# A change to a kernel

A Trainium2 kernel in raw Bass. Each change is traced through the code before it is run; then its result is given, and at the end why.

## The inputs

From the reference program:

~~~python
kernel_name = 'mk_sandwich_d1_jaxref_r2_46a774'
_drawn_inputs = setup_inputs
def setup_inputs(seed: int=0):
    np.random.seed(seed)
    _w = jnp.asarray
    def _L0_attn_setup():
        import jax, jax.numpy as jnp
        import numpy as np
        from jax import lax
        B, T, D, H = (4, 2048, 512, 16)
        d = D // H
        key = jax.random.key(seed)
        k0, k1, k2, k3, k4 = jax.random.split(key, 5)
        s = 1.0 / np.sqrt(D)
        x = jax.random.normal(k0, (B, T, D), dtype=jnp.float32)
        Wv = jax.random.normal(k1, (D, D), dtype=jnp.float32) * s
        Wo = jax.random.normal(k2, (D, D), dtype=jnp.float32) * s
        Wg = jax.random.normal(k3, (H, D), dtype=jnp.float32) * s
        Wb = jax.random.normal(k4, (H, D), dtype=jnp.float32) * s
        return {'x': x, 'Wv': Wv, 'Wo': Wo, 'Wg': Wg, 'Wb': Wb}
    _L0_attn_in = _L0_attn_setup()
    def _L0_ffn_setup():
        import jax, jax.numpy as jnp
        import numpy as np
        LN_EPS = 0.001
        EPS = 1e-05
        QB = 128.0
        def ste_round(x):
            return x + jax.lax.stop_gradient(jnp.round(x) - x)
        key = jax.random.key(seed)
        k1, k2 = jax.random.split(key)
        x = jax.random.normal(k1, (4, 4096, 512), dtype=jnp.float32)
        weight = jax.random.normal(k2, (512, 512), dtype=jnp.float32) * 0.02
        ln_gamma = jnp.ones((512,), dtype=jnp.float32)
        ln_beta = jnp.zeros((512,), dtype=jnp.float32)
        return {'x': x, 'weight': weight, 'ln_gamma': ln_gamma, 'ln_beta': ln_beta}
    _L0_ffn_in = _L0_ffn_setup()
    _d = {'L0_attn_x': _L0_attn_in['x'], 'L0_attn_Wv': _L0_attn_in['Wv'], 'L0_attn_Wo': _L0_attn_in['Wo'], 'L0_attn_Wg': _L0_attn_in['Wg'], 'L0_attn_Wb': _L0_attn_in['Wb'], 'L0_ffn_weight': _L0_ffn_in['weight'], 'L0_ffn_ln_gamma': _L0_ffn_in['ln_gamma'], 'L0_ffn_ln_beta': _L0_ffn_in['ln_beta']}
    _x0 = _d['L0_attn_x']
    _d['L0_attn_x'] = jax.random.normal(jax.random.fold_in(jax.random.key(seed), 1), (4, 4096, 512), dtype=_x0.dtype)
    del _x0
    return _d
def setup_inputs(seed=0):
    import zlib
    import numpy as np
    out = dict(_drawn_inputs(seed))
    spreads = {'L0_ffn_ln_gamma': (1.0, 0.2), 'L0_ffn_ln_beta': (0.0, 0.1)}
    factors = {}
    for name, (base, spread) in spreads.items():
        noise = np.random.default_rng([zlib.crc32(name.encode()), seed]).standard_normal(out[name].shape)
        drawn = base * np.exp(spread * noise) if base else spread * noise
        out[name] = jnp.asarray(drawn.astype(out[name].dtype))
    for name, factor in factors.items():
        out[name] = (out[name] * factor).astype(out[name].dtype)
    return out
~~~

## The kernel

This version passes the check below. Parts that the changes do not touch are left out, as marked.

~~~python
from contextlib import ExitStack
import concourse.bass as bass
from concourse import mybir
ALU = mybir.AluOpType
ACT = mybir.ActivationFunctionType
AX_X = mybir.AxisListType.X
F32 = mybir.dt.float32
F16 = mybir.dt.float16
I32 = mybir.dt.int32
RMAX = bass.bass_isa.ReduceOp.max
RADD = bass.bass_isa.ReduceOp.add
P = 128
B, T, D, H = 4, 4096, 512, 16
HD = D // H
C = P // B
KB = D // P
NT = T // C
BODY = 8
HALF = C // 2
LN_EPS = 1e-5
FFN_LN_EPS = 1e-3
QB, Q_EPS = 128.0, 1e-5
NORM2_MIN = 1e-24
LN_SHIFT = 40
G = 4
NG = NT // G
PARTS3 = ((0, 0), (0, 1), (1, 0))
def setup(nc, io, k):
    with ExitStack() as ctx:
        def sb(name, shape, dt=F32):
            return ctx.enter_context(nc.sbuf_tensor(name, shape, dt))
        def sem(name):
            return ctx.enter_context(nc.semaphore(name))
# ... lines 34 to 48 left out
        banks = [ctx.enter_context(nc.psum_tensor(f"sbank{i}", [P, D], F32)) for i in range(2)]
# ... lines 50 to 58 left out
        def _(sp):
            for n, src in (("v", io["Wv"]), ("o", io["Wo"]), ("f", io["Wf"])):
                sp.dma_start(raw[n][:, :, :], src.rearrange("(k p) n -> p k n", p=P)).then_inc(loaded[n], 16)
            sp.dma_start(raw_g[0:H, :], io["Wb"]).then_inc(loaded["g"], 16)
            sp.dma_start(raw_g[H:2 * H, :], io["Wg"]).then_inc(loaded["g"], 16)
            sp.dma_start(gb_rows[0:KB, :], io["gamma"].rearrange("(k p) -> k p", p=P)).then_inc(loaded["rows"], 16)
            sp.dma_start(gb_rows[KB:2 * KB, :], io["beta"].rearrange("(k p) -> k p", p=P)).then_inc(loaded["rows"], 16)
            for dst, src in ((k["gamma_bc"], io["gamma"]), (k["beta_bc"], io["beta"])):
                sp.dma_start(dst[:, :], src.rearrange("(a n) -> a n", a=1).to_broadcast([P, D])).then_inc(loaded["bc"], 16)
            sp.wait_ge(loaded["bc"], 32)
# ... lines 69 to 173 left out
LAG_LOAD = 12
LAG_STATS = 11
LAG_VAR = 10
LAG_XHAT = 9
LAG_TURN = 9
LAG_NORM = 8
LAG_V = 7
LAG_GRAM = 6
LAG_OUT = -1
LAG_Y = -2
LAG_RES = -3
LAG_STATS2 = -4
LAG_Z = -5
LAG_XN = -6
LAG_MAX = -7
FIRST, LAST = -LAG_LOAD, NT - 1 - LAG_MAX
def attention(nc, io, k):
    with ExitStack() as ctx:
        def sb(name, shape, dt=F32):
            return ctx.enter_context(nc.sbuf_tensor(name, shape, dt))
        def bank(name):
            return ctx.enter_context(nc.psum_tensor(name, [P, D], F32))
        def sem(name):
            return ctx.enter_context(nc.semaphore(name))
        x_in = sb("x_in", [P, 4, D])
        x_res = sb("x_res", [P, 4, D])
# ... lines 200 to 214 left out
        g_exp = sb("g_exp", [P, 2, 2 * H])
        g_den = sb("g_den", [P, 2 * H])
        gates = sb("gates", [P, 8, 2 * H])
        gate = sb("gate", [P, 8, H])
        key = sb("key", [P, 2, D])
        key_t = sb("key_t", [P, 8, H, C])
        key_b = sb("key_b", [P, 8, D])
        b_mask = sb("b_mask", [P, 2, H, C])
        m_t = sb("m_t", [P, 2, H, C])
        sys = sb("sys", [P, 2, C, C])
        prod = sb("prod", [P, 2, HALF * HALF])
        t_t = sb("t_t", [P, 2, 2, H, C])
        rhs = sb("rhs", [P, 2, D])
        err = sb("err", [P, 2, D])
        state = sb("state", [P, 2, D])
        pred = sb("pred", [P, D])
        o_g = sb("o_g", [P, 2, D])
        ot = sb("ot", [P, 2, 2, KB, P], F16)
        y_sum = sb("y_sum", [P, 2])
        y_mean = sb("y_mean", [P, 4, 2])
        y_var = sb("y_var", [P, 2])
        y_sc = sb("y_sc", [P, 2, 4])
        y_n = sb("y_n", [P, 2, D])
        x1 = sb("x1", [P, 4, D])
        z_sum = sb("z_sum", [P, 2])
        z_mean = sb("z_mean", [P, 4, 2])
        z_var = sb("z_var", [P, 2])
        z_sc = sb("z_sc", [P, 2, 5])
        z = sb("z", [P, 2, D])
        xn_g = sb("xn_g", [P, D])
        xn = sb("xn", [P, 2, D])
        ps_xt, ps_ot, ps_v, ps_g = bank("ps_xt"), bank("ps_ot"), bank("ps_v"), bank("ps_g")
        ps_gram, ps_chain, ps_s, ps_y = bank("ps_gram"), bank("ps_chain"), bank("ps_s"), bank("ps_y")
        x_loaded = [sem(f"x_loaded{i}") for i in range(4)]
        res_loaded = [sem(f"res_loaded{i}") for i in range(4)]
        x1_stored = [sem(f"x1_stored{i}") for i in range(4)]
        gate_done = [sem(f"gate_done{i}") for i in range(8)]
        elim_prod = [sem(f"elim_prod{i}") for i in range(2)]
        elim_done = [sem(f"elim_done{i}") for i in range(2)]
        names = """first_gate ln_sums ln_mean ln_var ln_veps ln_rstd ln_scale xhat_done sq_done xt_psum xt_hi xt_lo
            ss_sum ss_done ln_done rn0_done rn_sq rn_half rn_done v_psum g_psum v_done gexp_done gden_done gates_done gate_moved
            key_done keyt_done keyb_done bmask_done gram_psum mt_done
            sys_done diag_done tt_done
            pred_psum rhs_done err_psum err_done s_psum state_done
            pred_done o_done ot_psum ot_hi ot_lo y_psum
            y_sums y_mean y_var y_veps y_rstd y_scale yn_done x1_done
            z_sums z_mean z_var z_gain z_veps z_rstd z_scale z_done z_kept xng_done xn_done max_done""".split()
        s = {n: sem(n) for n in names}
        def spread(a):
            return a.unsqueeze(2).to_broadcast([P, H, HD])
        def heads(a):
            return a.rearrange("p (h e) -> p h e", h=H)
        def on(base, step, lag):
            n = times(base, BODY, step + lag)
            return n, (step + lag) % BODY, not isinstance(n, int) or 0 <= n < NT
        def upto(count):
            return min(count, NT) if isinstance(count, int) else count
        def times(base, many, more):
            return more if base is None else base * many + more
        def wait(eng, semaphore, count):
            if not isinstance(count, int) or count > 0:
                eng.wait_ge(semaphore, count)
        def quads(base, step, lag):
            return times(base, BODY // 4, (step + lag) // 4)
        def eights(base, step, lag):
            return times(base, BODY // 8, (step + lag) // 8)
        def run(eng, step):
            turns = (NT - LAG_LOAD) // BODY
            for j in range(FIRST, BODY):
                step(None, j)
            with eng.Fori(1, turns) as base:
                for i in range(BODY):
                    step(base, i)
            for j in range(turns * BODY, LAST + 1):
                step(None, j)
        def later(l, part):
            def at(ring):
                return xt[:, ring % 4, part, :, :].rearrange("p k (b t) -> p k b t", b=B)
            return (at(l + 3)[:, :, :, C - 1:C], at(l)[:, :, :, 0:C - 1],
                    ps_xt[:, :].rearrange("p (k b t) -> p k b t", k=KB, b=B))
        block = ctx.enter_context(nc.Block())
        def rows(t, base, step, lag):
            return t[:, bass.ds(times(base, BODY * C, (step + lag) * C), C), :]
        def tile(t, ring):
            return t[:, ring, :]
        @block.sync
        def _(sp):
            def step(base, j):
                n, l, live = on(base, j, LAG_LOAD)
                if live:
                    wait(sp, s["xhat_done"], n - 3)
                    wait(sp, s["sq_done"], n - 3)
                    wait(sp, s["ln_sums"], n - 3)
                    sp.dma_start(tile(x_in, l % 4), rows(io["x"], base, j, LAG_LOAD)).then_inc(x_loaded[l % 4], 16)
                n, l, live = on(base, j, LAG_GRAM)
                if live:
                    wait(sp, s["gates_done"], n + 1)
                    sp.dma_start(gate[1:P, l, :], gates[0:P - 1, l, H:2 * H]).then_inc(s["gate_moved"], 16)
                    wait(sp, s["gate_moved"], n * 16 + 16)
                    if isinstance(n, int) and n == 0:
                        sp.wait_ge(s["first_gate"], 1)
                    sp.dma_start(gate[0:P:C, l, :], gates[C - 1:P:C, (l - 1) % 8, H:2 * H]).then_inc(gate_done[l], 16)
                n, l, live = on(base, j, 0)
                if live:
                    wait(sp, s["x1_done"], n - 3)
                    sp.dma_start(tile(x_res, l % 4), rows(io["x"], base, j, 0)).then_inc(res_loaded[l % 4], 16)
                n, l, live = on(base, j, LAG_STATS2)
                if live:
                    wait(sp, s["x1_done"], n + 1)
                    sp.dma_start(k["x1_dram"][bass.ds(n, 1), :, :].rearrange("a p d -> (a p) d"),
                                 x1[:, l % 4, :]).then_inc(x1_stored[l % 4], 16)
# ... lines 326 to 329 left out
        def _(pool):
            pool.memset(state[:, 0, :], 0.0).then_inc(s["state_done"], 1)
            pool.memset(gates[:, BODY - 1, :], 0.0).then_inc(s["first_gate"], 1)
            def step(base, j):
# ... lines 334 to 362 left out
                if live:
                    wait(pool, s["gates_done"], n + 1)
                    wait(pool, s["mt_done"], n - 1)
                    wait(pool, s["s_psum"], n - 7)
                    beta = gates[:, l, 0:H]
                    pool.tensor_tensor(b_mask[:, l % 2, :, :], spread(beta),
                                       k["neg_mask"][:, :].unsqueeze(1).to_broadcast([P, H, C]), ALU.mult).then_inc(s["bmask_done"], 1)
                    pool.tensor_tensor(heads(key_b[:, l, :]), heads(key[:, l % 2, :]), spread(beta),
                                       ALU.mult).then_inc(s["keyb_done"], 1)
                n, l, live = on(base, j, LAG_RES)
                if live:
                    wait(pool, s["y_var"], n + 1)
                    wait(pool, s["yn_done"], n - 1)
                    sc = y_sc[:, l % 2, :]
                    pool.tensor_tensor(sc[:, 2:3], y_var[:, l % 2:l % 2 + 1], k["attn_eps"][:, :], ALU.add).then_inc(s["y_veps"], 1)
                    wait(pool, s["y_veps"], n + 1)
                    pool.tensor_tensor(sc[:, 0:1], sc[:, 2:3], k["neg_half"][:, :], ALU.pow).then_inc(s["y_rstd"], 1)
                    wait(pool, s["y_rstd"], n + 1)
                    pool.tensor_tensor(sc[:, 1:2], y_mean[:, l % 4, 0:1], sc[:, 0:1], ALU.mult).then_inc(s["y_scale"], 1)
                n, l, live = on(base, j, LAG_V)
                if live:
                    wait(pool, s["rn_done"], n + 1)
                    wait(pool, s["keyt_done"], n - 1)
                    wait(pool, s["keyb_done"], n - 1)
                    pool.tensor_tensor(heads(key[:, l % 2, :]), heads(x_hat[:, l % 4, :]), spread(rn[:, l % 2, :]),
                                       ALU.mult).then_inc(s["key_done"], 1)
                n, l, live = on(base, j, LAG_Z)
                if live:
                    wait(pool, s["z_var"], n + 1)
                    wait(pool, s["z_done"], n - 1)
                    sc = z_sc[:, l % 2, :]
                    pool.tensor_tensor(sc[:, 2:3], z_var[:, l % 2:l % 2 + 1], k["z_gain"][:, :], ALU.mult).then_inc(s["z_gain"], 1)
                    wait(pool, s["z_gain"], n + 1)
                    pool.tensor_tensor(sc[:, 3:4], sc[:, 2:3], k["z_eps"][:, :], ALU.add).then_inc(s["z_veps"], 1)
                    wait(pool, s["z_veps"], n + 1)
                    pool.tensor_tensor(sc[:, 0:1], sc[:, 3:4], k["neg_half"][:, :], ALU.pow).then_inc(s["z_rstd"], 1)
                    wait(pool, s["z_rstd"], n + 1)
                    pool.tensor_tensor(sc[:, 1:2], z_mean[:, l % 4, 0:1], sc[:, 0:1], ALU.mult).then_inc(s["z_scale"], 1)
                    wait(pool, s["z_scale"], n + 1)
                    pool.tensor_copy(k["z_scale"][:, bass.ds(n * 2, 2)], sc[:, 0:2]).then_inc(s["z_kept"], 1)
                n, l, live = on(base, j, LAG_XN)
                if live:
                    wait(pool, s["z_done"], n + 1)
                    wait(pool, s["xn_done"], n)
                    pool.tensor_tensor(xn_g[:, :], z[:, l % 2, :], k["gamma_bc"][:, :], ALU.mult).then_inc(s["xng_done"], 1)
                    wait(pool, s["xng_done"], n + 1)
                    wait(pool, s["max_done"], n - 1)
                    pool.tensor_tensor(xn[:, l % 2, :], xn_g[:, :], k["beta_bc"][:, :], ALU.add).then_inc(s["xn_done"], 1)
                n, l, live = on(base, j, LAG_RES)
                if live:
                    wait(pool, s["yn_done"], n + 1)
                    pool.wait_ge(res_loaded[l % 4], quads(base, j, LAG_RES) * 16 + 16)
                    if not isinstance(n, int) or n >= 4:
                        pool.wait_ge(x1_stored[l % 4], quads(base, j, LAG_RES) * 16)
                    wait(pool, s["z_done"], n - 3)
                    pool.tensor_tensor(x1[:, l % 4, :], y_n[:, l % 2, :], x_res[:, l % 4, :], ALU.add).then_inc(s["x1_done"], 1)
                n, l, live = on(base, j, 0)
                if live:
                    wait(pool, s["err_done"], n + 1)
                    wait(pool, s["o_done"], n)
                    pool.tensor_tensor(pred[:, :], val[:, l, :], err[:, l % 2, :], ALU.subtract).then_inc(s["pred_done"], 1)
                    wait(pool, s["pred_done"], n + 1)
# ... lines 425 to 430 left out
        def _(act):
            def step(base, j):
                n, l, live = on(base, j, LAG_RES)
                if live:
                    wait(act, s["y_psum"], n + 1)
                    wait(act, s["y_sums"], n)
                    wait(act, s["y_mean"], n - 1)
                    nc.scalar.activation(unread["y", "sum"][:, :], ps_y[:, :], ACT.Copy,
                                         accum_out=y_sum[:, l % 2:l % 2 + 1]).then_inc(s["y_sums"], 1)
                n, l, live = on(base, j, LAG_STATS2)
                if live:
# ... lines 442 to 475 left out
                if live:
                    wait(act, s["ln_scale"], n + 1)
                    act.wait_ge(x_loaded[l % 4], quads(base, j, LAG_XHAT) * 16 + 16)
                    wait(act, s["xt_psum"], n - 3)
                    wait(act, s["key_done"], n - 3)
                    sc = ln_sc[:, l % 2, :]
                    nc.scalar.activation(x_hat[:, l % 4, :], x_in[:, l % 4, :], ACT.Identity,
                                         scale=sc[:, 0:1], bias=sc[:, 1:2]).then_inc(s["xhat_done"], 1)
                    wait(act, s["ss_sum"], n - 1)
                    nc.scalar.activation(x_sq[:, l % 2, :], x_in[:, l % 4, :], ACT.Square,
                                         scale=sc[:, 0:1], bias=sc[:, 1:2]).then_inc(s["sq_done"], 1)
                n, l, live = on(base, j, LAG_NORM)
                if live:
                    wait(act, s["ss_done"], n + 1)
                    wait(act, s["rn0_done"], n)
                    nc.scalar.activation(ss_ln[:, :], ss[:, l % 2, :], ACT.Ln, scale=float(2 ** LN_SHIFT)).then_inc(s["ln_done"], 1)
                    wait(act, s["ln_done"], n + 1)
                    wait(act, s["rn_done"], n - 1)
                    nc.scalar.activation(rn0[:, l % 2, :], ss_ln[:, :], ACT.Exp, scale=-0.5,
                                         bias=k["rn_bias"][:, 0:1]).then_inc(s["rn0_done"], 1)
                n, l, live = on(base, j, LAG_RES)
                if live:
                    wait(act, s["y_scale"], n + 1)
                    wait(act, s["x1_done"], n - 1)
                    sc = y_sc[:, l % 2, :]
                    nc.scalar.activation(y_n[:, l % 2, :], ps_y[:, :], ACT.Identity,
                                         scale=sc[:, 0:1], bias=sc[:, 1:2]).then_inc(s["yn_done"], 1)
                n, l, live = on(base, j, LAG_Z)
                if live:
                    wait(act, s["z_scale"], n + 1)
                    wait(act, s["xng_done"], n - 1)
                    wait(act, s["x1_done"], n + 1)
                    sc = z_sc[:, l % 2, :]
                    nc.scalar.activation(z[:, l % 2, :], x1[:, l % 4, :], ACT.Identity,
                                         scale=sc[:, 0:1], bias=sc[:, 1:2]).then_inc(s["z_done"], 1)
                n, l, live = on(base, j, LAG_V)
                if live:
                    wait(act, s["v_psum"], n + 1)
                    wait(act, s["o_done"], n - 7)
                    wait(act, s["rhs_done"], n - 7)
                    nc.scalar.activation(val[:, l, :], ps_v[:, :], ACT.Copy).then_inc(s["v_done"], 1)
                n, l, live = on(base, j, 0)
                if live:
# ... lines 519 to 549 left out
        def _(dve):
            def pair(base, j, ahead):
                q = j // 2 + ahead
                return times(base, BODY // 2, q), base is not None or 0 <= q < NT // 2, q % 2, times(base, BODY // 4, q // 2)
            def systems(base, j):
                q, live, r, _ = pair(base, j, 2)
                if live and j % 2 == 0:
                    wait(dve, s["mt_done"], q * 2 + 2)
                    wait(dve, s["tt_done"], q - 1)
                    dve.transpose(sys[:, r, :, :], m_t[:, :, :, :].rearrange("p a h i -> p i (a h)")).then_inc(s["sys_done"], 1)
            def diagonal(base, j):
                q, live, r, _ = pair(base, j, 2)
                if live and j % 2 == 0:
                    dve.wait_ge(s["sys_done"], q + 1)
                    flat = sys[:, r, :, :].rearrange("p i k -> p (i k)")
                    dve.memset(flat[:, 0:C * C:C + 1], 1.0).then_inc(s["diag_done"], 1)
            def solve(base, j, part):
                lo, hi = (1, 8) if j % 2 == 0 else (8, HALF)
                mine = range(lo + (hi - lo) * part // 3, lo + (hi - lo) * (part + 1) // 3)
                for c in mine:
                    old, young = (pair(base, j, 1), c + HALF - 1), (pair(base, j, 2), c)
                    for (q, live, r, before), c in (old, young):
                        if not live:
                            continue
                        shape = [P, C - 1 - c, c]
                        tmp = prod[:, r, 0:(C - 1 - c) * c].rearrange("p (i k) -> p i k", k=c)
                        if c == 1:
                            dve.wait_ge(s["diag_done"], q + 1)
                        else:
                            dve.wait_ge(elim_done[r], before * (C - 2) + (c - 1))
                        dve.tensor_tensor(tmp, sys[:, r, c + 1:C, c:c + 1].to_broadcast(shape),
                                          sys[:, r, c:c + 1, 0:c].to_broadcast(shape), ALU.mult).then_inc(elim_prod[r], 1)
                    for (q, live, r, before), c in (old, young):
                        if not live:
                            continue
                        dst = sys[:, r, c + 1:C, 0:c]
                        tmp = prod[:, r, 0:(C - 1 - c) * c].rearrange("p (i k) -> p i k", k=c)
                        dve.wait_ge(elim_prod[r], before * (C - 2) + c)
                        dve.tensor_tensor(dst, dst, tmp, ALU.add).then_inc(elim_done[r], 1)
            def solved(base, j):
                q, live, r, before = pair(base, j, 1)
                if live and j % 2 == 1:
                    dve.wait_ge(elim_done[r], before * (C - 2) + (C - 2))
                    wait(dve, s["err_psum"], q * 2 - 2)
                    dve.transpose(t_t[:, r, :, :, :].rearrange("p a h i -> p i (a h)"), sys[:, r, :, :]).then_inc(s["tt_done"], 1)
            def step(base, j):
                n, l, live = on(base, j, LAG_GRAM)
                if live:
                    wait(dve, s["key_done"], n + 1)
                    wait(dve, s["pred_psum"], n - 7)
                    wait(dve, s["gram_psum"], n - 7)
                    dve.transpose(key_t[:, l, :, :], heads(key[:, l % 2, :])).then_inc(s["keyt_done"], 1)
                n, l, live = on(base, j, 0)
                if live:
                    wait(dve, s["pred_psum"], n + 1)
                    wait(dve, s["v_done"], n + 1)
                    wait(dve, s["err_psum"], n - 1)
                    dve.tensor_tensor(rhs[:, l % 2, :], val[:, l, :], ps_chain[:, :], ALU.subtract).then_inc(s["rhs_done"], 1)
# ... lines 608 to 617 left out
                if k_live:
                    wait(dve, s["sq_done"], m + 1)
                    wait(dve, s["ss_done"], m)
                    dve.tensor_reduce(ss_raw[:, :], heads(x_sq[:, k_l % 2, :]), AX_X, ALU.add).then_inc(s["ss_sum"], 1)
                if live:
                    wait(dve, s["rn_sq"], n + 1)
# ... lines 624 to 626 left out
                if k_live:
                    wait(dve, s["ss_sum"], m + 1)
                    wait(dve, s["ln_done"], m - 1)
                    wait(dve, s["rn_half"], m - 1)
                    dve.tensor_scalar(ss[:, k_l % 2, :], ss_raw[:, :], NORM2_MIN, None, ALU.max).then_inc(s["ss_done"], 1)
                if live:
                    wait(dve, s["rn_half"], n + 1)
                    wait(dve, s["key_done"], n - 1)
                    dve.scalar_tensor_tensor(out=rn[:, l % 2, :], in0=t[:, 1, :], scalar=1.5, in1=y,
                                             op0=ALU.add, op1=ALU.mult).then_inc(s["rn_done"], 1)
                solve(base, j, 1)
                o, o_l, o_live = on(base, j, LAG_OUT)
                if o_live:
                    wait(dve, s["ot_hi"], o + 1)
                    wait(dve, s["y_psum"], o - 1)
                    dve.tensor_tensor(ot[:, o_l % 2, 1, :, :].rearrange("p k t -> p (k t)"), ps_ot[:, :],
                                      ot[:, o_l % 2, 0, :, :].rearrange("p k t -> p (k t)"), ALU.subtract).then_inc(s["ot_lo"], 1)
                n, l, live = on(base, j, LAG_TURN)
                if live:
                    wait(dve, s["xt_hi"], n + 1)
                    wait(dve, s["g_psum"], n - 3)
                    (last_hi, most_hi, src), (last, most, _) = later(l, 0), later(l, 1)
                    dve.tensor_tensor(last, src[:, :, :, 0:1], last_hi, ALU.subtract)
                    dve.tensor_tensor(most, src[:, :, :, 1:C], most_hi, ALU.subtract).then_inc(s["xt_lo"], 1)
                n, l, live = on(base, j, LAG_V)
                if live:
                    wait(dve, s["gexp_done"], n + 1)
                    wait(dve, s["gates_done"], n)
                    dve.tensor_scalar(g_den[:, :], g_exp[:, l % 2, :], 1.0, None, ALU.add).then_inc(s["gden_done"], 1)
                m, m_l, m_live = on(base, j, LAG_GRAM)
                if m_live:
                    wait(dve, s["gram_psum"], m + 1)
                    wait(dve, s["bmask_done"], m + 1)
                    wait(dve, s["sys_done"], times(base, BODY // 2, (j + LAG_GRAM) // 2))
                    flat = m_t[:, m_l % 2, :, :].rearrange("p h i -> p (h i)")
                    dve.tensor_tensor(flat, ps_gram[:, :], b_mask[:, m_l % 2, :, :].rearrange("p h i -> p (h i)"),
                                      ALU.mult).then_inc(s["mt_done"], 1)
                if live:
                    wait(dve, s["gden_done"], n + 1)
                    wait(dve, gate_done[(l + 1) % 8], eights(base, j, LAG_V + 1) * 16)
                    wait(dve, s["keyb_done"], n - 7)
                    wait(dve, s["o_done"], n - 7)
                    dve.reciprocal(gates[:, l, :], g_den[:, :]).then_inc(s["gates_done"], 1)
                solve(base, j, 2)
                n, l, live = on(base, j, LAG_MAX)
                if live:
                    wait(dve, s["xn_done"], n + 1)
                    dve.tensor_reduce(k["row_max"][:, bass.ds(n, 1)], xn[:, l % 2, :], AX_X, ALU.max,
                                      apply_absolute_value=True).then_inc(s["max_done"], 1)
                solved(base, j)
            run(dve, step)
        @block.tensor
        def _(pe):
            def blocks():
                for h in range(H):
                    for b in range(B):
                        yield h, slice(C * b, C * b + C), slice(HD * h, HD * h + HD)
            def chain_ready(base, j):
                n, l, live = on(base, j, 0)
                if live:
                    wait(pe, s["state_done"], n + 1)
                    wait(pe, s["keyt_done"], n + 1)
            def error_ready(base, j):
                n, l, live = on(base, j, 0)
                if live:
                    wait(pe, s["tt_done"], times(base, BODY // 2, j // 2 + 1))
                    wait(pe, s["rhs_done"], n + 1)
            def gram_ready(base, j):
                n, l, live = on(base, j, LAG_GRAM)
                if live:
                    wait(pe, s["mt_done"], n)
                    wait(pe, s["keyt_done"], n + 1)
            def update_ready(base, j):
                n, l, live = on(base, j, 0)
                if live:
                    wait(pe, s["keyb_done"], n + 1)
                    wait(pe, s["err_done"], n + 1)
            def project(out, lhs, weights, steps):
                for i in steps:
                    kb, (a, w) = i // 3, PARTS3[i % 3]
                    last = pe.matmul(out, lhs[:, a, kb, :], weights[:, w, kb, :], start=(i == 0), stop=(i == 3 * KB - 1))
                return last
            WHOLE = 3 * KB
            PART = WHOLE // 2
            def step(base, j):
# ... lines 712 to 727 left out
                if live:
                    for h, q, e in blocks():
                        last = pe.matmul(ps_gram[q, e], key_t[q, l, h, :], key_t[q, l, h, :], start=True, stop=True)
                    last.then_inc(s["gram_psum"], 1)
                if v_live:
                    project(ps_v[:, :], xt[:, v_l % 4], k["wv"], range(PART, WHOLE - 1))
                error_ready(base, j)
                if v_live:
                    project(ps_v[:, :], xt[:, v_l % 4], k["wv"], range(WHOLE - 1, WHOLE)).then_inc(s["v_psum"], 1)
                n, l, live = on(base, j, 0)
                if live:
# ... lines 739 to 744 left out
                    wait(pe, s["o_done"], n + 1)
                    for kb in range(KB):
                        last = pe.transpose(ps_ot[:, P * kb:P * kb + P], o_g[:, l % 2, P * kb:P * kb + P], k["ident"][:, :])
                    last.then_inc(s["ot_psum"], 1)
                n, l, live = on(base, j, LAG_TURN)
                if live:
                    wait(pe, s["xt_lo"], n)
                    wait(pe, s["xhat_done"], n + 1)
                    for kb in range(KB):
                        last = pe.transpose(ps_xt[:, P * kb:P * kb + P], x_hat[:, l % 4, P * kb:P * kb + P], k["ident"][:, :])
                    last.then_inc(s["xt_psum"], 1)
                if v_live:
                    wait(pe, s["gexp_done"], v)
                    project(ps_g[:, 0:2 * H], xt[:, v_l % 4], k["wgb"], range(WHOLE)).then_inc(s["g_psum"], 1)
                y, y_l, y_live = on(base, j, LAG_Y)
                if y_live:
                    wait(pe, s["yn_done"], y)
                    wait(pe, s["ot_lo"], y + 1)
                    project(ps_y[:, :], ot[:, y_l % 2], k["wo"], range(PART - 1))
                update_ready(base, j)
                if y_live:
                    project(ps_y[:, :], ot[:, y_l % 2], k["wo"], range(PART - 1, PART))
                n, l, live = on(base, j, 0)
# ... lines 768 to 772 left out
                if y_live:
                    project(ps_y[:, :], ot[:, y_l % 2], k["wo"], range(PART, WHOLE - 1))
                    chain_ready(base, j + 1)
                    project(ps_y[:, :], ot[:, y_l % 2], k["wo"], range(WHOLE - 1, WHOLE)).then_inc(s["y_psum"], 1)
            run(pe, step)
FLAG_LOAD = 5
FLAG_Z = 3
FLAG_T = 2
FLAG_CLIP = 1
FBODY = 8
def feed_forward(nc, io, k):
    with ExitStack() as ctx:
        def sb(name, shape, dt=F32):
            return ctx.enter_context(nc.sbuf_tensor(name, shape, dt))
        def sem(name):
            return ctx.enter_context(nc.semaphore(name))
# ... lines 789 to 797 left out
        x1 = sb("f_x1", [P, FBODY, G, D])
        sc = sb("f_sc", [P, 2, G, 2])
# ... lines 800 to 810 left out
        ps_z = [ctx.enter_context(nc.psum_tensor(f"ps_z{i}", [P, G * P], F32)) for i in range(KB)]
        ps_f = [ctx.enter_context(nc.psum_tensor(f"ps_f{i}", [P, D], F32)) for i in range(G)]
# ... lines 813 to 817 left out
        def run(eng, step):
            for j in range(-FLAG_LOAD, FBODY):
                step(None, j)
            with eng.Fori(1, NG // FBODY - 1) as base:
                for i in range(FBODY):
                    step(base, i)
            for j in range(NG - FBODY, NG + 1):
                step(None, j)
        def on(base, step, lag):
            g = step + lag if base is None else base * FBODY + (step + lag)
            return g, (step + lag) % FBODY, not isinstance(g, int) or 0 <= g < NG
        def wait(eng, semaphore, count):
            if not isinstance(count, int) or count > 0:
                eng.wait_ge(semaphore, count)
# ... lines 832 to 834 left out
            def step(base, j):
                g, r, live = on(base, j, FLAG_LOAD)
                if live:
                    wait(sp, s["f_res"], (g - (FBODY - 1)) * G)
                    sp.dma_start(x1[:, r, :, :], k["x1_dram"][bass.ds(g * G, G), :, :].rearrange("g p d -> p g d"))\
                      .then_inc(loaded[r], 16)
                g, r, live = on(base, j, -1)
                if live:
                    sp.wait_ge(s["f_res"], g * G + G)
                    for b in range(B):
                        dst = io["out"][b, bass.ds(g * G * C, G * C), :].rearrange("(g t) d -> t g d", g=G)
                        sp.dma_start(dst, res[C * b:C * b + C, r % 2, :, :]).then_inc(stored[r % 2], 16)
# ... lines 847 to 875 left out
            def step(base, j):
                half(base, j, -1, 1)
                half(base, j, 0, 0)
# ... lines 879 to 882 left out
            def inputs(base, j, blocks):
                g, r, live = on(base, j, FLAG_T)
                for kb in blocks if live else ():
                    act.wait_ge(s["f_zt"], g * KB + (kb + 1))
                    if kb == 0:
                        wait(act, s["f_clip"], g)
                    nc.scalar.activation(u[:, kb, :], ps_z[kb][:, :], ACT.Identity, scale=gb[:, kb:kb + 1],
                                         bias=gb[:, KB + kb:KB + kb + 1]).then_inc(s["f_u"], 1)
            def outputs(base, j, lag, q):
                g, r, live = on(base, j, lag)
                for i in (2 * q, 2 * q + 1) if live else ():
                    if i == 2 * q:
                        act.wait_ge(s["f_ysc"], g * 2 + (q + 1))
                    wait(act, s["f_res"], (g - 1) * G + (i + 1))
                    nc.scalar.activation(yn[:, i, :], ps_f[i][:, :], ACT.Identity, scale=ysc[:, r % 2, i, 0:1],
                                         bias=ysc[:, r % 2, i, 1:2]).then_inc(s["f_yn"], 1)
            def step(base, j):
                outputs(base, j, -1, 1)
                g, r, live = on(base, j, FLAG_CLIP)
                if live:
                    act.wait_ge(s["f_clip"], g + 1)
                    wait(act, s["f_y"], (g - 1) * G)
                    nc.scalar.activation(xq[:, r % 2, 0, :, :], uc[:, :, :], ACT.Copy).then_inc(s["f_hi"], 1)
                inputs(base, j, (0, 1))
                outputs(base, j, 0, 0)
                inputs(base, j, (2, 3))
# ... lines 909 to 911 left out
            dve.tensor_reduce(top[:, :], k["row_max"][:, :], AX_X, ALU.max).then_inc(s["f_rowtop"], 1)
# ... lines 913 to 925 left out
            def sums(base, j, lag, i):
                g, r, live = on(base, j, lag)
                if live:
                    dve.wait_ge(s["f_y"], g * G + (i + 1))
                    wait(dve, s["f_ysc"], g * 2 - 2)
                    wait(dve, s["f_stats"], (g - 1) * G + (i + 1))
                    dve.bn_stats(raw[:, i, :], ps_f[i][:, :]).then_inc(s["f_sums"], 1)
            def summed(base, j, lag, i):
                g, r, live = on(base, j, lag)
                if live:
                    dve.wait_ge(s["f_sums"], g * G + (i + 1))
            def stats(base, j, lag, i):
                g, r, live = on(base, j, lag)
                if live:
                    dve.bn_aggr(mv[:, r % 2, i, :], raw[:, i, :]).then_inc(s["f_stats"], 1)
            def norm(base, j, tiles):
                g, r, live = on(base, j, FLAG_Z)
                for i in tiles if live else ():
                    if i == 0:
                        dve.wait_ge(loaded[r], (g - r) * (16 // FBODY) + 16)
                        wait(dve, s["f_zt"], (g - 1) * KB)
                        dve.wait_ge(s["f_sc"], g + 1)
                    dve.tensor_scalar(z[:, r % 2, i, :], x1[:, r, i, :], sc[:, r % 2, i, 0:1], sc[:, r % 2, i, 1:2],
                                      ALU.mult, ALU.add).then_inc(s["f_z"], 1)
            def step(base, j):
                sums(base, j, -1, 3)
                summed(base, j, -1, 3)
                g, r, live = on(base, j, FLAG_Z)
                if live:
                    wait(dve, s["f_z"], (g - 1) * G)
                    dve.tensor_copy(sc[:, r % 2, :, :].rearrange("p g c -> p (g c)"),
                                    k["z_scale"][:, bass.ds(g * (2 * G), 2 * G)]).then_inc(s["f_sc"], 1)
                stats(base, j, -1, 2)
                stats(base, j, -1, 3)
                g, r, live = on(base, j, FLAG_CLIP)
                if live:
                    dve.wait_ge(s["f_u"], g * KB + KB)
                    wait(dve, s["f_lo"], g)
                    wait(dve, s["f_hi"], g)
                    dve.tensor_scalar(uc[:, :, :], u[:, :, :], QB - Q_EPS, -(QB - Q_EPS), ALU.min, ALU.max).then_inc(s["f_clip"], 1)
                sums(base, j, 0, 0)
                norm(base, j, (0, 1, 2))
                sums(base, j, 0, 1)
                summed(base, j, 0, 1)
                norm(base, j, (3,))
                stats(base, j, 0, 0)
                stats(base, j, 0, 1)
                if live:
                    dve.wait_ge(s["f_hi"], g + 1)
                    wait(dve, s["f_y"], (g - 1) * G)
                    dve.tensor_tensor(xq[:, r % 2, 1, :, :], uc[:, :, :], xq[:, r % 2, 0, :, :], ALU.subtract).then_inc(s["f_lo"], 1)
                sums(base, j, 0, 2)
# ... lines 978 to 980 left out
            def turn(base, j, kb):
                g, r, live = on(base, j, FLAG_T)
                if live:
                    if kb == 0:
                        pe.wait_ge(s["f_z"], g * G + G)
                    wait(pe, s["f_u"], (g - 1) * KB + (kb + 1))
                    for i in range(G):
                        last = pe.transpose(ps_z[kb][:, P * i:P * i + P], z[:, r % 2, i, P * kb:P * kb + P], k["ident"][:, :])
                    last.then_inc(s["f_zt"], 1)
            def step(base, j):
                g, r, live = on(base, j, 0)
                for i in range(G):
                    if live:
                        if i == 0:
                            pe.wait_ge(s["f_lo"], g + 1)
                        wait(pe, s["f_yn"], (g - 1) * G + (i + 1))
                        for m in range(2 * KB):
                            kb, a = m // 2, m % 2
                            last = pe.matmul(ps_f[i][:, :], xq[:, r % 2, a, kb, P * i:P * i + P], k["wq"][:, kb, :],
                                             start=(m == 0), stop=(m == 2 * KB - 1))
                        last.then_inc(s["f_y"], 1)
                    turn(base, j, i)
            run(pe, step)
def build(nc, x, Wv, Wo, Wg, Wb, Wf, gamma, beta, out):
    io = dict(x=x, Wv=Wv, Wo=Wo, Wg=Wg, Wb=Wb, Wf=Wf, gamma=gamma, beta=beta, out=out)
    with ExitStack() as ctx:
        def sb(name, shape, dt=F32):
            return ctx.enter_context(nc.sbuf_tensor(name, shape, dt))
        k = dict(
# ... lines 1010 to 1017 left out
            row_max=sb("row_max", [P, NT]),
            x1_dram=nc.dram_tensor("x1_scratch", (NT, P, D), F32).ap(),
# ... lines 1020 to 1023 left out
_INS = ["L0_attn_x", "L0_attn_Wv", "L0_attn_Wo", "L0_attn_Wg", "L0_attn_Wb", "L0_ffn_weight", "L0_ffn_ln_gamma", "L0_ffn_ln_beta"]
def kernel(**inputs):
# ... lines 1026 to 1031 left out
    for name in _INS:
        a = _np.ascontiguousarray(inputs[name])
        arrays[f"in_{name}"] = a
        args.append(nc.dram_tensor(f"in_{name}", a.shape, _mybir.dt.from_np(a.dtype), kind="ExternalInput").ap())
    out = nc.dram_tensor("out_0", (B, T, D), F32, kind="ExternalOutput").ap()
# ... lines 1037 to 1040 left out
~~~

## The check

Each version is built for the chip and then run in the instruction-level simulator with its race detector on. The run must end, and the outputs must be finite and agree with the reference within bounds. A version can fail by a data race, a semaphore race, a deadlock, NaN or inf, wrong values, a read of memory that it has not written, or a refusal by the build. The simulator fills memory that was never written with NaN and refuses most reads of bytes that still belong to an earlier tile.

## Change 1, to the kernel above

~~~diff
--- before.py
+++ after.py
@@ -222,7 +222,6 @@
         b_mask = sb("b_mask", [P, 2, H, C])
         m_t = sb("m_t", [P, 2, H, C])
         sys = sb("sys", [P, 2, C, C])
-        prod = sb("prod", [P, 2, HALF * HALF])
         t_t = sb("t_t", [P, 2, 2, H, C])
         rhs = sb("rhs", [P, 2, D])
         err = sb("err", [P, 2, D])
@@ -234,7 +233,7 @@
         y_mean = sb("y_mean", [P, 4, 2])
         y_var = sb("y_var", [P, 2])
         y_sc = sb("y_sc", [P, 2, 4])
-        y_n = sb("y_n", [P, 2, D])
+        x_shift = sb("x_shift", [P, 2, D])
         x1 = sb("x1", [P, 4, D])
         z_sum = sb("z_sum", [P, 2])
         z_mean = sb("z_mean", [P, 4, 2])
@@ -243,8 +242,11 @@
         z = sb("z", [P, 2, D])
         xn_g = sb("xn_g", [P, D])
         xn = sb("xn", [P, 2, D])
-        ps_xt, ps_ot, ps_v, ps_g = bank("ps_xt"), bank("ps_ot"), bank("ps_v"), bank("ps_g")
+        ps_elim, ps_ot, ps_v, ps_g = bank("ps_elim"), bank("ps_ot"), bank("ps_v"), bank("ps_g")
         ps_gram, ps_chain, ps_s, ps_y = bank("ps_gram"), bank("ps_chain"), bank("ps_s"), bank("ps_y")
+        ps_xt = ps_gram
+        most = (HALF - 1) * HALF
+        prod = ps_elim[:, 0:2 * most].rearrange("p (r n) -> p r n", r=2)
         x_loaded = [sem(f"x_loaded{i}") for i in range(4)]
         res_loaded = [sem(f"res_loaded{i}") for i in range(4)]
         x1_stored = [sem(f"x1_stored{i}") for i in range(4)]
@@ -257,7 +259,7 @@
             sys_done diag_done tt_done
             pred_psum rhs_done err_psum err_done s_psum state_done
             pred_done o_done ot_psum ot_hi ot_lo y_psum
-            y_sums y_mean y_var y_veps y_rstd y_scale yn_done x1_done
+            y_sums y_mean y_var y_veps y_rstd y_scale shift_done x1_done
             z_sums z_mean z_var z_gain z_veps z_rstd z_scale z_done z_kept xng_done xn_done max_done""".split()
         s = {n: sem(n) for n in names}
         def spread(a):
@@ -372,7 +374,7 @@
                 n, l, live = on(base, j, LAG_RES)
                 if live:
                     wait(pool, s["y_var"], n + 1)
-                    wait(pool, s["yn_done"], n - 1)
+                    wait(pool, s["x1_done"], n - 1)
                     sc = y_sc[:, l % 2, :]
                     pool.tensor_tensor(sc[:, 2:3], y_var[:, l % 2:l % 2 + 1], k["attn_eps"][:, :], ALU.add).then_inc(s["y_veps"], 1)
                     wait(pool, s["y_veps"], n + 1)
@@ -408,14 +410,6 @@
                     wait(pool, s["xng_done"], n + 1)
                     wait(pool, s["max_done"], n - 1)
                     pool.tensor_tensor(xn[:, l % 2, :], xn_g[:, :], k["beta_bc"][:, :], ALU.add).then_inc(s["xn_done"], 1)
-                n, l, live = on(base, j, LAG_RES)
-                if live:
-                    wait(pool, s["yn_done"], n + 1)
-                    pool.wait_ge(res_loaded[l % 4], quads(base, j, LAG_RES) * 16 + 16)
-                    if not isinstance(n, int) or n >= 4:
-                        pool.wait_ge(x1_stored[l % 4], quads(base, j, LAG_RES) * 16)
-                    wait(pool, s["z_done"], n - 3)
-                    pool.tensor_tensor(x1[:, l % 4, :], y_n[:, l % 2, :], x_res[:, l % 4, :], ALU.add).then_inc(s["x1_done"], 1)
                 n, l, live = on(base, j, 0)
                 if live:
                     wait(pool, s["err_done"], n + 1)
@@ -495,11 +489,11 @@
                                          bias=k["rn_bias"][:, 0:1]).then_inc(s["rn0_done"], 1)
                 n, l, live = on(base, j, LAG_RES)
                 if live:
+                    act.wait_ge(res_loaded[l % 4], quads(base, j, LAG_RES) * 16 + 16)
+                    wait(act, s["x1_done"], n - 1)
                     wait(act, s["y_scale"], n + 1)
-                    wait(act, s["x1_done"], n - 1)
-                    sc = y_sc[:, l % 2, :]
-                    nc.scalar.activation(y_n[:, l % 2, :], ps_y[:, :], ACT.Identity,
-                                         scale=sc[:, 0:1], bias=sc[:, 1:2]).then_inc(s["yn_done"], 1)
+                    nc.scalar.activation(x_shift[:, l % 2, :], x_res[:, l % 4, :], ACT.Identity,
+                                         bias=y_sc[:, l % 2, 1:2]).then_inc(s["shift_done"], 1)
                 n, l, live = on(base, j, LAG_Z)
                 if live:
                     wait(act, s["z_scale"], n + 1)
@@ -593,12 +587,6 @@
                     wait(dve, s["err_psum"], q * 2 - 2)
                     dve.transpose(t_t[:, r, :, :, :].rearrange("p a h i -> p i (a h)"), sys[:, r, :, :]).then_inc(s["tt_done"], 1)
             def step(base, j):
-                n, l, live = on(base, j, LAG_GRAM)
-                if live:
-                    wait(dve, s["key_done"], n + 1)
-                    wait(dve, s["pred_psum"], n - 7)
-                    wait(dve, s["gram_psum"], n - 7)
-                    dve.transpose(key_t[:, l, :, :], heads(key[:, l % 2, :])).then_inc(s["keyt_done"], 1)
                 n, l, live = on(base, j, 0)
                 if live:
                     wait(dve, s["pred_psum"], n + 1)
@@ -634,25 +622,6 @@
                     wait(dve, s["key_done"], n - 1)
                     dve.scalar_tensor_tensor(out=rn[:, l % 2, :], in0=t[:, 1, :], scalar=1.5, in1=y,
                                              op0=ALU.add, op1=ALU.mult).then_inc(s["rn_done"], 1)
-                solve(base, j, 1)
-                o, o_l, o_live = on(base, j, LAG_OUT)
-                if o_live:
-                    wait(dve, s["ot_hi"], o + 1)
-                    wait(dve, s["y_psum"], o - 1)
-                    dve.tensor_tensor(ot[:, o_l % 2, 1, :, :].rearrange("p k t -> p (k t)"), ps_ot[:, :],
-                                      ot[:, o_l % 2, 0, :, :].rearrange("p k t -> p (k t)"), ALU.subtract).then_inc(s["ot_lo"], 1)
-                n, l, live = on(base, j, LAG_TURN)
-                if live:
-                    wait(dve, s["xt_hi"], n + 1)
-                    wait(dve, s["g_psum"], n - 3)
-                    (last_hi, most_hi, src), (last, most, _) = later(l, 0), later(l, 1)
-                    dve.tensor_tensor(last, src[:, :, :, 0:1], last_hi, ALU.subtract)
-                    dve.tensor_tensor(most, src[:, :, :, 1:C], most_hi, ALU.subtract).then_inc(s["xt_lo"], 1)
-                n, l, live = on(base, j, LAG_V)
-                if live:
-                    wait(dve, s["gexp_done"], n + 1)
-                    wait(dve, s["gates_done"], n)
-                    dve.tensor_scalar(g_den[:, :], g_exp[:, l % 2, :], 1.0, None, ALU.add).then_inc(s["gden_done"], 1)
                 m, m_l, m_live = on(base, j, LAG_GRAM)
                 if m_live:
                     wait(dve, s["gram_psum"], m + 1)
@@ -661,6 +630,44 @@
                     flat = m_t[:, m_l % 2, :, :].rearrange("p h i -> p (h i)")
                     dve.tensor_tensor(flat, ps_gram[:, :], b_mask[:, m_l % 2, :, :].rearrange("p h i -> p (h i)"),
                                       ALU.mult).then_inc(s["mt_done"], 1)
+                n, l, live = on(base, j, LAG_RES)
+                if live:
+                    wait(dve, s["z_done"], n - 3)
+                    if not isinstance(n, int) or n >= 4:
+                        dve.wait_ge(x1_stored[l % 4], quads(base, j, LAG_RES) * 16)
+                    wait(dve, s["shift_done"], n + 1)
+                    dve.scalar_tensor_tensor(out=x1[:, l % 4, :], in0=ps_y[:, :], scalar=y_sc[:, l % 2, 0:1], in1=x_shift[:, l % 2, :],
+                                             op0=ALU.mult, op1=ALU.add).then_inc(s["x1_done"], 1)
+                solve(base, j, 1)
+                n, l, live = on(base, j, LAG_MAX)
+                if live:
+                    wait(dve, s["xn_done"], n + 1)
+                    dve.tensor_reduce(k["row_max"][:, bass.ds(n, 1)], xn[:, l % 2, :], AX_X, ALU.max,
+                                      apply_absolute_value=True).then_inc(s["max_done"], 1)
+                o, o_l, o_live = on(base, j, LAG_OUT)
+                if o_live:
+                    wait(dve, s["ot_hi"], o + 1)
+                    wait(dve, s["y_psum"], o - 1)
+                    dve.tensor_tensor(ot[:, o_l % 2, 1, :, :].rearrange("p k t -> p (k t)"), ps_ot[:, :],
+                                      ot[:, o_l % 2, 0, :, :].rearrange("p k t -> p (k t)"), ALU.subtract).then_inc(s["ot_lo"], 1)
+                n, l, live = on(base, j, LAG_TURN)
+                if live:
+                    wait(dve, s["xt_hi"], n + 1)
+                    wait(dve, s["g_psum"], n - 3)
+                    (last_hi, most_hi, src), (last, most, _) = later(l, 0), later(l, 1)
+                    dve.tensor_tensor(last, src[:, :, :, 0:1], last_hi, ALU.subtract)
+                    dve.tensor_tensor(most, src[:, :, :, 1:C], most_hi, ALU.subtract).then_inc(s["xt_lo"], 1)
+                n, l, live = on(base, j, LAG_V)
+                if live:
+                    wait(dve, s["key_done"], n + 1)
+                    wait(dve, s["pred_psum"], n - 7)
+                    wait(dve, s["gram_psum"], n - 7)
+                    dve.transpose(key_t[:, l, :, :], heads(key[:, l % 2, :])).then_inc(s["keyt_done"], 1)
+                n, l, live = on(base, j, LAG_V)
+                if live:
+                    wait(dve, s["gexp_done"], n + 1)
+                    wait(dve, s["gates_done"], n)
+                    dve.tensor_scalar(g_den[:, :], g_exp[:, l % 2, :], 1.0, None, ALU.add).then_inc(s["gden_done"], 1)
                 if live:
                     wait(dve, s["gden_done"], n + 1)
                     wait(dve, gate_done[(l + 1) % 8], eights(base, j, LAG_V + 1) * 16)
@@ -668,11 +675,6 @@
                     wait(dve, s["o_done"], n - 7)
                     dve.reciprocal(gates[:, l, :], g_den[:, :]).then_inc(s["gates_done"], 1)
                 solve(base, j, 2)
-                n, l, live = on(base, j, LAG_MAX)
-                if live:
-                    wait(dve, s["xn_done"], n + 1)
-                    dve.tensor_reduce(k["row_max"][:, bass.ds(n, 1)], xn[:, l % 2, :], AX_X, ALU.max,
-                                      apply_absolute_value=True).then_inc(s["max_done"], 1)
                 solved(base, j)
             run(dve, step)
         @block.tensor
@@ -694,7 +696,7 @@
             def gram_ready(base, j):
                 n, l, live = on(base, j, LAG_GRAM)
                 if live:
-                    wait(pe, s["mt_done"], n)
+                    wait(pe, s["xt_lo"], upto(times(base, BODY, j + LAG_TURN)))
                     wait(pe, s["keyt_done"], n + 1)
             def update_ready(base, j):
                 n, l, live = on(base, j, 0)
@@ -748,7 +750,7 @@
                     last.then_inc(s["ot_psum"], 1)
                 n, l, live = on(base, j, LAG_TURN)
                 if live:
-                    wait(pe, s["xt_lo"], n)
+                    wait(pe, s["mt_done"], upto(times(base, BODY, j + LAG_GRAM + 1)))
                     wait(pe, s["xhat_done"], n + 1)
                     for kb in range(KB):
                         last = pe.transpose(ps_xt[:, P * kb:P * kb + P], x_hat[:, l % 4, P * kb:P * kb + P], k["ident"][:, :])
@@ -758,7 +760,7 @@
                     project(ps_g[:, 0:2 * H], xt[:, v_l % 4], k["wgb"], range(WHOLE)).then_inc(s["g_psum"], 1)
                 y, y_l, y_live = on(base, j, LAG_Y)
                 if y_live:
-                    wait(pe, s["yn_done"], y)
+                    wait(pe, s["x1_done"], y)
                     wait(pe, s["ot_lo"], y + 1)
                     project(ps_y[:, :], ot[:, y_l % 2], k["wo"], range(PART - 1))
                 update_ready(base, j)
~~~

### Trace

1. Hunks, in order.
   - `prod` leaves SBUF. `y_n` becomes `x_shift` [P,2,D].
   - Bank `ps_xt` becomes `ps_elim`. `ps_xt = ps_gram` makes the x_hat transposes and the Gram product share one bank. `prod` is a view of `ps_elim`.
   - Semaphore `yn_done` becomes `shift_done`.
   - Pool: the y_sc guard becomes `x1_done`, and the x1 add is removed with its four waits.
   - ACT: `x_shift = x_res + bias`, waiting on `res_loaded`, `x1_done` and `y_scale`.
   - DVE: the key_t transpose moves from LAG_GRAM to LAG_V. The `m_t` product moves before `solve(base, j, 1)`. A new x1 `scalar_tensor_tensor` is added. The row max moves earlier.
   - PE: `gram_ready` trades `mt_done` for `xt_lo`. The TURN transpose trades `xt_lo` for `mt_done`. The y projection waits for `x1_done`.

2. Space and operands. HALF is 16, so `most` is 15*16 = 240 and the view takes 480 of 512 fp32 columns. The largest (31-c)*c is 240 (c = 15 or 16), so every `tmp` fits. The bank total stays at eight. DVE writes fp32 to PSUM; the elimination add then has one PSUM input, `tmp`, with `dst` in SBUF. The Trainium skill's PSUM page allows one PSUM tensor input to a VectorE instruction, so both forms are legal. The x1 instruction also has only `ps_y` in PSUM; its scalar and `x_shift` are in SBUF. Only DVE is seen to touch `ps_elim`, ordered by `elim_prod` and `elim_done`.

3. Does the new x1 path have every producer? ACT waits `res_loaded` and `y_scale` n+1, then increments `shift_done`; DVE waits `shift_done` n+1. That carries `y_sc` columns 0 and 1. `y_var` and the scale chain follow `y_psum`, so `ps_y` is complete. `x_shift` slot n%2 is freed by `x1_done` n-1, meaning x1 of chunk n-2. `x_res` slot n%4 is reloaded after `x1_done` n-3. PE reuses `ps_y` after `wait(pe, s["x1_done"], y)`. The x1 slot keeps its `z_done` and `x1_stored` waits, now on DVE. The arithmetic is unchanged: y*scale + (x + bias).

4. Can the moved DVE waits form a cycle? At step j, x1 is for chunk j-3, projected by PE in step j-1, and DVE's first instruction of step j already needs PE's prediction of step j. ACT's NORM before the shift needs `ss_done` of chunk j+8, which DVE issues before x1. The printed Pool lines between need gates from step j-1. The row max takes chunk j-7, whose xn Pool makes in step j-1. key_t of chunk j+7 needs `key_done` j+8; Pool's key follows waits on `rn_done` j+8 (DVE step j-1) and `keyt_done` j+6. No backward edge appears in the printed lines.

5. key_t ring. For n = j+7, slot n%8 was used by chunk j-1; `pred_psum` n-7 = j covers its prediction, and `gram_psum` covers its Gram. Gram of chunk j+6 needs `keyt_done` j+7, produced in DVE step j-1.

6. Shared bank, middle trip, j = 40. Gram of chunk 46 waits `xt_lo` 49, so chunk 48 (turned in step 39) has been read. `xt_lo` itself waits `xt_hi`, so ACT has read it too. The transpose of chunk 49 waits `mt_done` 47, so Gram 46 has been read. DVE issues `m_t` of 46 before `xt_lo` of 49. The alternation closes.

7. Last trips. TURN is dead from j = 119 (119+9 = 128). Gram of chunk 126 at j = 120 waits `xt_lo` min(129,128) = 128 and `keyt_done` 127. Is Gram 125 read by then? DVE step 119 issues `m_t` of 125 before key_t of 126. The vector page says a next op that is not held may start early, yet the queue is in order and the count of `keyt_done` follows the later instruction; the VectorE queue is strict FIFO per the PSUM page. That edge is therefore carried by queue order rather than a direct wait.

8. First trips. TURN goes live at j = -9, Gram only at j = -6.
   - j = -9: chunk 0 is transposed into the bank; `mt_done` min(-2,128) is -2, so `wait` emits nothing. ACT then makes `xt_hi`, and DVE reads `src` for `xt_lo` 1.
   - j = -8: chunk 1 is transposed into the same bank. `mt_done` count is -1, again no wait. The old `wait(pe, s["xt_lo"], n)` with n = 1 is gone. Only `xhat_done` 2 remains.
   - j = -7: chunk 2, `mt_done` count 0, no wait.
   Gram is not live in these steps, so `gram_ready` emits no `xt_lo` wait either.

9. Does another line order DVE's read of chunk 0 before PE's write of chunk 1? At j = -8, `v` is -1, y is negative and chunk 0's chain is not live, so the PE lines printed under those conditions emit nothing. `xhat_done` 2 comes from ACT, whose printed waits for chunk 1 are `ln_scale` 2, `x_loaded`, `xt_psum` -2 and `key_done` -2. ACT may already have issued `xt_hi` of chunk 0 in its queue, but that does not finish DVE's `xt_lo`, which starts only after `xt_hi`. `ss_done` 1, which would follow DVE's `xt_lo`, is awaited by ACT's NORM after x_hat of chunk 1, too late to help. The ln chain on Pool is partly left out; no printed wait of it names a DVE result.

10. For j = -7 the V projection of chunk 0 needs the shifted xt of chunks 0 and 1, so a wait on `xt_lo` probably stands in the left-out PE lines and would cover chunk 2. It cannot cover chunk 1 at j = -8 if it stands under `v_live`.

11. Weighing. The steady state and the x1 rewrite hold. The start-up pair is left open: PE writes `ps_xt` for chunk 1 while DVE's two subtractions of chunk 0 may still read that bank. The PSUM page says PE-write against VectorE-read on one bank and quadrant is a collision, with no arbitration. It is met at the second transpose, earlier than anything in step 7. Forecast: a data race on the shared bank in the prologue, with the hidden ln chain as the main doubt.

Verdict before the run: it fails with a data race (chance of passing: 30 in 100).

### Result

The version failed with a data race.

~~~text
PsumBankConflict: PSUM bank conflict (core 0): PE WRITE(ps_gram) and the earlier DVE READ(ps_gram) both use PSUM bank 4, partitions 0-31, and nothing orders them: the earlier instruction is DVE instruction #28 and engine PE is only synchronized with DVE instructions through #24.
Prior Instruction I-4834 : DVE TensorTensor out=[dt.float16@xt_set+512:[[4096, 128], [32, 16], [1, 31]]] in=[dt.float32@ps_gram_set+1:[[512, 128], [32, 16], [1, 31]], dt.float16@xt_set:[[4096, 128], [32, 16], [1, 31]]] op=AluOpType.subtract  update:S[xt_lo]++1
Current Instruction I-8686 :  PE Matmult wait:S[xhat_done]>=2 out=[dt.float32@ps_gram_set:[[512, 128], [1, 128]]] in=[dt.float32@ident_set:[[128, 128], [1, 128]], dt.float32@x_hat_set+512:[[2048, 128], [1, 128]]] start_tensor_calc=True stop_tensor_calc=True is_transpose=True tile_size=(128, 128) tile_position=(0, 0) 
~~~

## Trying a fix

Steps 8 and 9 found this. PE's I-8686 waits `xhat_done` >= 2, so it transposes chunk 1 into bank 4; DVE #28, I-4834, reads chunk 0 there, and PE knows DVE only through #24. The TURN transpose needs its lost `xt_lo` wait beside `mt_done`.

~~~diff
--- before.py
+++ after.py
@@ -751,4 +751,5 @@
                 n, l, live = on(base, j, LAG_TURN)
                 if live:
+                    wait(pe, s["xt_lo"], n)
                     wait(pe, s["mt_done"], upto(times(base, BODY, j + LAG_GRAM + 1)))
                     wait(pe, s["xhat_done"], n + 1)
~~~

Chunk 1 now waits `xt_lo` 1 and chunk 2 waits `xt_lo` 2; each count comes from the preceding DVE step and follows ACT's `xt_hi`. Once Gram is live, `gram_ready` has already waited for the same count, so no cycle is added there. Gram 126 still rests on `keyt_done` 127, queued after `m_t` 125. The remaining risk is a fault in left-out lines that the stop at chunk 1 hid. Chance of passing: 85 in 100.

The patched version passed the check.

The run confirms that a direct `xt_lo` wait in PE's TURN block orders the start-up pair; it was one simulated run, not a chip. The patch cures the fault: at most chunks 1 and 2 gain order, chunk 2 only if no left-out wait already covers it, and from j = -6 the wait repeats `gram_ready`'s count. The call of `gram_ready` stands in left-out lines, so it is inferred that it has already waited when TURN begins. It keeps the shared bank. No hunk of the change was tested alone.

## Why change 1 failed

Before the change, `wait(pe, s["xt_lo"], n)` stood in the TURN block itself, so it held whether or not Gram was live; in `gram_ready` it does not.

The rule that decides the case is on the Trainium skill's PSUM page: a TensorE write and a VectorE read in one bank and quadrant must be ordered. The hardware does not arbitrate, so an overlap on a chip would raise an error and can corrupt the read.

The trace in hindsight. The trace's forecast was right, and steps 8 and 9 decided it. Step 3's "arithmetic is unchanged" holds only in exact algebra: the bias was first added to the scaled y and is now first added to x, so the fp32 roundings can differ. Step 9's clause that `ss_done` 1 "would follow DVE's `xt_lo`" rests on a left-out lag; within one printed step the `ss_done` line comes before TURN, and the conclusion does not need it. Step 10's `xt_lo` wait under `v_live` is a guess at left-out lines. The failing run settles the doubt over the ln chain: it did not order the pair. Step 7's queue-order edge at the tail is unchanged in the patched version, and the check accepted it there.

To carry over. When two producers come to share a PSUM bank and each waits for the other's reader, check the first and last steps, where only one producer is live: the read of its own earlier output must be ordered before its next write there too, by a direct wait or through another one.
